# A change to a kernel

A Trainium2 kernel in raw Bass. Each change is traced through the code before it is run; then its result is given, and at the end why.

## The inputs

From the reference program:

~~~python
kernel_name = 'mk_adaln_d1_jaxref_r8_f7d8bc'
~~~

The reference program's inputs, by name, type and shape:

~~~text
L0_attn_x: float32 [16, 512, 128]
L0_attn_Win: float32 [128, 256]
L0_attn_bin_: float32 [256]
L0_attn_Bp: float32 [256, 16]
L0_attn_Cp: float32 [16, 256]
L0_attn_Dp: float32 [256]
L0_attn_Wout: float32 [256, 128]
L0_attn_bout: float32 [128]
L0_ffn_Wr: float32 [128, 8]
L0_ffn_br: float32 [8]
L0_ffn_W1: float32 [8, 128, 512]
L0_ffn_b1: float32 [8, 512]
L0_ffn_g1: float32 [8, 512]
L0_ffn_be1: float32 [8, 512]
L0_ffn_W2: float32 [8, 512, 128]
L0_ffn_b2: float32 [8, 128]
L0_ffn_g2: float32 [8, 128]
L0_ffn_be2: float32 [8, 128]
L0_c: float32 [16, 128]
L0_wmod: float32 [128, 768]
~~~

## The kernel

This version passes the check below. Parts that the changes do not touch are left out, as marked.

~~~python
from contextlib import ExitStack
import concourse.bass as bass
from concourse import mybir
def adaln_ssm_moe_kernel(nc, x_in, win_in, bin_in, bp_in, cp_in, dp_in, wout_in, bout_in, wr_in, br_in,
                         w1_in, b1_in, g1_in, be1_in, w2_in, b2_in, g2_in, be2_in, c_in, wmod_in, out):
    F32, F32R, BF16 = mybir.dt.float32, mybir.dt.float32r, mybir.dt.bfloat16
    I32, U32 = mybir.dt.int32, mybir.dt.uint32
    ALU = mybir.AluOpType
    ACT = mybir.ActivationFunctionType
    AX = mybir.AxisListType.X
    B, L, D = x_in.shape
    P = 128
    J = L // P
    T = B * L
    NT = T // P
    DI, NS = bp_in.shape
    CI = DI // P
    E, _, F = w1_in.shape
    CF = F // P
    TOPK = 2
    EPS = 1e-5
    DECAY = 0.9
    REGION = T + P
    EXPERT_TILES = TOPK * NT + E - 1
    SPARE = E * REGION
# ... lines 26 to 31 stand in the diff
    rows_d = nc.dram_tensor("expert_rows", (SPARE + NSPARE * P, ROW), F32, kind="Internal").ap()
    results_d = nc.dram_tensor("expert_results", (TOPK * T, D), F32, kind="Internal").ap()
    results_v = results_d.rearrange("(n p k) d -> p n (k d)", p=P, k=TOPK)
    sums_d = nc.dram_tensor("column_sums", (2, E, D), F32, kind="Internal").ap()
    gates_d = nc.dram_tensor("gate_b_rows", (1, B * D), F32, kind="Internal").ap()
    with ExitStack() as ctx:
        def sb(name, shape, dt=F32):
            return ctx.enter_context(nc.sbuf_tensor(name, shape, dt))
        def sem(name):
            return ctx.enter_context(nc.semaphore(name))
        bank = [ctx.enter_context(nc.psum_tensor(f"bank{n}", [P, 512], F32)) for n in range(8)]
        X = sb("X", [P, NT, D])
# ... lines 44 to 47 left out
        g2 = sb("g2", [P, E, D])
        be2 = sb("be2", [P, E, D])
# ... lines 50 to 56 left out
        wmod = sb("wmod", [P, 6 * D])
# ... lines 58 to 84 left out
        b1_parts = sb("b1_parts", [P, E, F], F32R)
        onesr = sb("onesr", [P, P], F32R)
        onesf = sb("onesf", [P, P])
        offs = sb("offs", [P, P], I32)
        ident = sb("ident", [P, P])
        before = sb("before", [P, P], BF16)
        ones = sb("ones", [P, P], BF16)
# ... lines 92 to 98 left out
        token = sb("token", [P, NT])
        padding = sb("padding", [P, ROW])
        lead = sb("lead", [P, NT])
        n1 = [sb(f"n1_{q}", [P, J, D]) for q in range(2)]
        h1T = [sb(f"h1T_{q}", [P, L]) for q in range(2)]
        xi = [sb(f"xi_{q}", [P, CI, L]) for q in range(2)]
# ... lines 105 to 111 left out
        hv = [sb(f"hv_{q}", [P, 2 * J]) for q in range(2)]
        rs = [sb(f"rs_{q}", [P, 2 * J]) for q in range(2)]
# ... lines 114 to 120 stand in the diff
        hot = [sb(f"hot_{q}", [P, J, TOPK, E]) for q in range(2)]
        hots = [sb(f"hots_{q}", [P, J, E], BF16) for q in range(2)]
        hotsum = [sb(f"hotsum_{q}", [P, E]) for q in range(2)]
# ... lines 124 to 130 stand in the diff
        nt_f = sb("nt_f", [P, E])
# ... lines 132 to 152 stand in the diff
        rT = h2T
        stf = [sb(f"stf_{q}", [P, 6]) for q in range(2)]
        mve = [sb(f"mve_{q}", [P, 2, 2]) for q in range(2)]
        sde = [sb(f"sde_{q}", [P, 2]) for q in range(2)]
        rse = [sb(f"rse_{q}", [P, 2]) for q in range(2)]
        v0 = [wmod[:, n * D:(n + 1) * D] for n in range(2)]
# ... lines 159 to 173 stand in the diff
        YGB = len(ygb)
        XL = B // 2
        x_loaded = [sem(f"x_loaded{n}") for n in range(XL)]
        small_loaded = sem("small_loaded")
        mod_loaded = sem("mod_loaded")
        w1_loaded = [sem(f"w1_loaded{q}") for q in range(2)]
        w2_loaded, gains_loaded, rows_loaded = (
            sem("w2_loaded"), sem("gains_loaded"), sem("rows_loaded"))
        b2_loaded = sem("b2_loaded")
        w1hi_ready, w1lo_ready = sem("w1hi_ready"), sem("w1lo_ready")
        spare_stored = sem("spare_stored")
        pool_consts = sem("pool_consts")
        dve_setup, act_setup, pe_setup = sem("dve_setup"), sem("act_setup"), sem("pe_setup")
        gb_stored, gb_loaded, b1_stored = sem("gb_stored"), sem("gb_loaded"), sem("b1_stored")
        (n1_ready, t1_done, h1T_ready, xi0_done, xi1_done, xi0_ready, xi1_ready, z_done, u_done, skip_ready,
         scan_ready, mix_ready, mix_done) = [sem(n) for n in (
             "n1_ready", "t1_done", "h1T_ready", "xi0_done", "xi1_done", "xi0_ready", "xi1_ready", "z_done",
             "u_done", "skip_ready", "scan_ready", "mix_ready", "mix_done")]
        (x1_ready, n2_ready, t2_done, h2T_ready, back_done, logit_done, rows_ready, logit_ready, best_ready,
         besti_ready, hot_ready, hots_ready, carry_ready, rank_done, place_ready, placed_ready, slot_ready,
         hotsum_ready, ids_ready) = [sem(n) for n in (
             "x1_ready", "n2_ready", "t2_done", "h2T_ready", "back_done", "logit_done", "rows_ready", "logit_ready",
             "best_ready", "besti_ready", "hot_ready", "hots_ready", "carry_ready", "rank_done", "place_ready",
             "placed_ready", "slot_ready", "hotsum_ready", "ids_ready")]
# ... lines 198 to 208 stand in the diff
             "t3_done", "h3hi_ready", "h3lo_ready", "h_done", "r_ready", "tr_done", "rT_ready", "y_done", "stf_ready", "v0_ready",
             "v_ready", "sty_ready", "vg_ready", "vs_ready", "y_ready", "target_ready")]
        mve_ready, sde_ready, rse_ready = sem("mve_ready"), sem("sde_ready"), sem("rse_ready")
        results_stored = [sem(f"results_stored{n}") for n in range(RESULTS)]
        gate_ready = sem("gate_ready")
        y01_loaded = [sem(f"y01_loaded{n}") for n in range(Y_SLOTS)]
        y0g_ready, ysum_ready, ygb_ready, osum_done, o_ready = (
            sem("y0g_ready"), sem("ysum_ready"), sem("ygb_ready"), sem("osum_done"), sem("o_ready"))
        out_stored = sem("out_stored")
        block = ctx.enter_context(nc.Block())
# ... lines 219 to 238 stand in the diff
                    return None
                _, values = nc.values_load_multi_w_load_instructions(
                    experts[0:1, bass.ds(start + -oldest % 4, count)], engines=(name,), min_val=0, max_val=E - 1,
                    skip_runtime_bounds_check_because="a count of experts, cut off at E - 1")
                return values
            def peeled(begin, end):
                start = max(begin + oldest, 0)
# ... lines 246 to 252 stand in the diff
                    step(turn * TURN + n, n, lambda k: loaded[k - oldest + n])
            peeled(LOOP2[1], LAST2 + 1)
        def wide(ap):
            return ap.rearrange("p (o d) -> p o d", o=1)
        def tiles(b):
            return bass.ds(b * J, J)
        @block.sync
        def _(sp):
# ... lines 261 to 278 left out
            def on_every_partition(src):
                return src.rearrange("(o e) d -> o e d", o=1).broadcast_to([P, E, D])
            def load_w1(n):
                if n >= 2:
                    sp.wait_ge(w1lo_ready, n - 1)
                sp.dma_start(w1_raw[n % 2], w1_in[n * W1E:(n + 1) * W1E].rearrange("e p f -> p e f")).then_inc(w1_loaded[n % 2], 16)
            load_w1(0)
            load_w1(1)
            sp.wait_ge(pool_consts, 7)
            sp.dma_start(b2_rows[0:1, :, :], b2_in.rearrange("(o e) d -> o e d", o=1)).then_inc(b2_loaded, 16)
            for n in range(2, XL):
# ... lines 290 to 297 stand in the diff
            sp.dma_start(sums_d, w2_sums).then_inc(sums_stored, 16)
            sp.wait_ge(sums_stored, 16)
            for to, row in ((c2[:], 0), (means[:, 0:E, :], 1)):
# ... lines 301 to 322 stand in the diff
                return sp.value_load(tile_row[0:1, bass.ds(i, 1)], min_val=0, max_val=SPARE + (NSPARE - 1) * P)
            def load_next(i, n):
                start = first_row(i)
                sp.wait_ge(t3_done, i + 1 - SLOTS)
                sp.wait_ge(target_ready, i + 1 - SLOTS)
                load_rows(i, n, start)
            for n in range(SLOTS):
                load_rows(n, n, starts[n])
# ... lines 331 to 337 stand in the diff
                load_next(i, i % SLOTS)
            for n in range(RESULTS):
                sp.wait_ge(results_stored[n], 16 * ((EXPERT_TILES + RESULTS - 1 - n) // RESULTS))
            def load_results(b, n):
                sp.dma_start(y01[n], results_v[:, tiles(b), :]).then_inc(y01_loaded[n], 16)
            def store_out(b):
                sp.wait_ge(o_ready, b + 1)
                sp.dma_start(out_v[:, tiles(b), :], X[:, tiles(b), :]).then_inc(out_stored, 16)
# ... lines 346 to 356 left out
        @block.gpsimd
        def _(pool):
# ... lines 359 to 370 stand in the diff
                PIECES = 4
                width = F // PIECES
                for m in range(PIECES):
                    cut = slice(m * width, (m + 1) * width)
                    nc.gpsimd.tensor_copy(W1hi[:, part, cut], w1_raw[n % 2][:, :, cut]).then_inc(w1hi_ready, 1)
                for m in range(PIECES):
                    cut = slice(m * width, (m + 1) * width)
# ... lines 378 to 402 stand in the diff
                pool.wait_ge(y_ready, i + 1)
                pool.nop(nofuse=True)
# ... lines 405 to 408 left out
            pool.wait_ge(rows_loaded, 32)
            pool.wait_ge(table_ready, 1)
            def turn_of_results(turn, count, first):
                _, expert = nc.values_load_multi_w_load_instructions(
                    pool_experts[0:1, bass.ds(turn * TURN, count)], engines=(mybir.EngineType.Pool,), min_val=0,
# ... lines 414 to 422 stand in the diff
            store_results(EXPERT_TILES - 1, (EXPERT_TILES - 1) % TURN)
        @block.scalar
        def _(act):
            act.wait_ge(mod_loaded, 32)
            nc.scalar.activation(c_act[:], c_sb[:], ACT.Silu).then_inc(act_setup, 1)
            def split_b1():
                act.wait_ge(gains_loaded, 48)
                act.wait_ge(dve_setup, SETUP_PADDING)
                nc.scalar.activation(b1hi[:], b1f[:], ACT.Copy).then_inc(act_setup, 1)
                nc.scalar.activation(onesr[:], onesf[:], ACT.Copy).then_inc(act_setup, 1)
            def normalise(b, dst, x_tiles, rs_, nm_, ready):
                for j in range(J):
                    ins = nc.scalar.activation(dst[:, j:j + 1, :], X[:, bass.ds(b * J + j, 1), :], ACT.Identity,
# ... lines 436 to 442 stand in the diff
                if on(s, B):
                    act.wait_ge(xi0_done, s + 1)
                    nc.scalar.activation(xi[q][:, 0, :], bank[1][:], ACT.Silu, bias=bcol[:, 0:1]).then_inc(xi0_ready, 1)
                    act.wait_ge(xi1_done, s + 1)
                    nc.scalar.activation(xi[q][:, 1, :], bank[2][:], ACT.Silu, bias=bcol[:, 1:2]).then_inc(xi1_ready, 1)
                if on(s - 2, B):
                    act.wait_ge(t2_done, s - 1)
                    nc.scalar.activation(h2T[q][:], bank[6][:], ACT.Identity, bias=mod[:, 3, bass.ds(s - 2, 1)],
                                         scale=mod[:, 4, bass.ds(s - 2, 1)]).then_inc(h2T_ready, 1)
                if on(s + 1, B):
                    act.wait_ge(nm_ready, s + 2)
                    normalise(s + 1, n1[1 - q], J, rs[1 - q], nm[1 - q], n1_ready)
                if on(s, B):
                    act.wait_ge(u_done, s + 1)
                    nc.scalar.activation(skip[q][:], bank[4][:], ACT.Identity, bias=ga_bout[:, bass.ds(s, 1)],
                                         scale=mod[:, 2, bass.ds(s, 1)]).then_inc(skip_ready, 1)
                if isinstance(s, int) and s == -1:
                    act.wait_ge(dve_setup, SETUP_GB)
                if on(s + 1, B):
                    act.wait_ge(t1_done, s + 2)
                    nc.scalar.activation(h1T[1 - q][:], bank[0][:], ACT.Identity, bias=mod[:, 0, bass.ds(s + 1, 1)],
# ... lines 464 to 479 stand in the diff
                if on(s + 1, EXPERT_TILES):
                    act.wait_ge(t3_done, s + 2)
                    nc.scalar.activation(h3hi[1 - q][:], bank[7 - q][:, 0:P], ACT.Copy).then_inc(h3hi_ready, 1)
# ... lines 483 to 490 left out
                if on(s - 1, EXPERT_TILES):
                    act.wait_ge(tr_done, s)
                    nc.scalar.activation(rT[1 - q][:], bank[3 * q][:], ACT.Copy).then_inc(rT_ready, 1)
# ... lines 494 to 507 stand in the diff
                if not first:
                    act.wait_ge(ysum_ready, b - 1)
                for j in range(J):
                    ins = nc.scalar.activation(y0g[q][:, j, :], y01[n][:, j, 0:D], ACT.Copy,
                                               scale=gate[:, 0, bass.ds(b * J + j, 1)])
# ... lines 513 to 529 left out
        def _(dve):
# ... lines 531 to 535 left out
            dve.wait_ge(pool_consts, 6)
            vec.tensor_scalar(ident[:], offs[:], 0.0, None, ALU.is_equal)
            vec.tensor_scalar(before[:], offs[:], 0.0, None, ALU.is_gt)
# ... lines 539 to 545 stand in the diff
            vec.memset(eps[:], EPS)
            mark(vec.memset(padding[:], 0.0))
# ... lines 548 to 571 left out
            def gains_setup():
# ... lines 573 to 576 left out
                assert done[0] == SETUP_SUMS
# ... lines 578 to 596 stand in the diff
                if on(c, B):
                    dve.wait_ge(logit_done, c + 1)
                    vec.tensor_tensor(logit[p][:], bank[7][:, 0:J * E].rearrange("p (j e) -> p j e", j=J),
                                      br[:].rearrange("p (o e) -> p o e", o=1).broadcast_to([P, J, E]),
                                      ALU.add).then_inc(logit_ready, 1)
# ... lines 602 to 625 left out
                if on(c, B):
                    dve.wait_ge(besti_ready, c + 1)
                    vec.tensor_tensor(
                        hot[p][:], iota_e[:].rearrange("p (a b e) -> p a b e", a=1, b=1).broadcast_to([P, J, TOPK, E]),
# ... lines 630 to 641 stand in the diff
                    vec.tensor_tensor(xa, xa, bank[5][:].rearrange("p (j d) -> p j d", j=J), ALU.add).then_inc(x1_ready, 1)
                if on(a, B):
                    dve.wait_ge(x1_ready, s)
# ... lines 645 to 675 left out
                if any_norm:
# ... lines 677 to 681 left out
                    vec.tensor_scalar(rs[q][:, both].bitcast(I32), ve[q][:, both].bitcast(I32), -0.5, float(0x5F3759DF),
                                      ALU.mult, ALU.add).then_inc(guess_ready, 1)
                square(0)
                times_v(0)
# ... lines 686 to 691 stand in the diff
                square(1)
                if on(c, B):
                    dve.wait_ge(hotsum_ready, c + 1)
                    vec.tensor_tensor(carry[:], carry[:], hotsum[p][:], ALU.add).then_inc(carry_ready, 1)
                times_v(1)
                if on(c, B):
                    dve.wait_ge(place_ready, c + 1)
                    vec.tensor_tensor(placed[p][:], hot[p][:],
                                      place[p][:].rearrange("p j (o e) -> p j o e", o=1).broadcast_to([P, J, TOPK, E]),
                                      ALU.mult).then_inc(placed_ready, 1)
                refine(1)
                square(2)
# ... lines 704 to 710 stand in the diff
                    dve.wait_ge(newton[2][2], s + 3)
                    vec.scalar_tensor_tensor(nm[q][:, both], mv[q][:, both, 0], -1.0, rs[q][:, both], ALU.mult,
                                             ALU.mult).then_inc(nm_ready, 1)
# ... lines 714 to 721 left out
                if isinstance(s, int) and s == 1:
                    dve.wait_ge(sums_done, 1)
                    dve.wait_ge(b2_loaded, 16)
                    for half in range(2):
                        part = slice(half * E // 2, (half + 1) * E // 2)
# ... lines 727 to 733 stand in the diff
            dve.wait_ge(pe_setup, 3)
            mark(vec.tensor_tensor(cpT[:], bank[3][:, 0:CI * NS].rearrange("p (c s) -> p c s", c=CI), bp[:], ALU.mult))
# ... lines 736 to 738 left out
            for ch in range(CI):
                vec.tensor_scalar(wz[:, ch, :], wout[:, ch, :], ccol[:, ch:ch + 1], None, ALU.mult)
# ... lines 741 to 775 stand in the diff
                    dve.wait_ge(results_stored[n % RESULTS], (i - SLOTS - n % RESULTS) * (16 // RESULTS) + 16)
                vec.scalar_tensor_tensor(target[n][:], hrow[n][:, D + 1:D + 2], tile_e[:, bass.ds(i, 1)],
                                         hrow[n][:, D:D + 1], ALU.not_equal, ALU.add).then_inc(target_ready, 1)
            def expert_step(s, n, expert):
# ... lines 780 to 813 left out
                if on(s - 1, EXPERT_TILES):
                    dve.wait_ge(stf_ready, s)
                    dve.nop(nofuse=True)
# ... lines 817 to 822 stand in the diff
            def sums(b, n, first):
# ... lines 824 to 840 left out
        def _(pe):
            mm, tr = nc.tensor.matmul, nc.tensor.transpose
# ... lines 843 to 866 left out
            def transpose_batch(to, of):
# ... lines 868 to 874 stand in the diff
                    mm(bank[1][:], win[:, 0:P], h1T[q][:], start=True, stop=True).then_inc(xi0_done, 1)
                    mm(bank[2][:], win[:, P:2 * P], h1T[q][:], start=True, stop=True).then_inc(xi1_done, 1)
# ... lines 877 to 879 left out
                if on(s - 2, B):
# ... lines 881 to 883 left out
                    if on(s - 3, B):
                        pe.wait_ge(rows_ready, s - 2)
                    transpose_batch(6, lambda j: n2[q][:, j, :]).then_inc(t2_done, 1)
# ... lines 887 to 892 stand in the diff
                           start=False, stop=False)
                    if on(s - 4, B):
                        pe.wait_ge(carry_ready, s - 3)
# ... lines 896 to 909 left out
                if on(s - 2, B):
                    pe.wait_ge(h2T_ready, s - 1)
                    if on(s - 3, B):
                        pe.wait_ge(place_ready, s - 2)
# ... lines 914 to 919 left out
                if isinstance(s, int) and s == 0:
# ... lines 921 to 930 stand in the diff
            pe.wait_ge(table_ready, 1)
            def expert_step(s, n, expert):
                q, p = n % 2, 1 - n % 2
                if on(s + 1, EXPERT_TILES):
                    row_slot = (n + 1) % SLOTS
                    pe.wait_ge(hrow_loaded[row_slot], (s + 1 + SLOTS - row_slot) * (16 // SLOTS))
                    tr(bank[6 + p][:, 0:P], hrow[row_slot][:, 0:D], ident[:]).then_inc(t3_done, 1)
# ... lines 938 to 952 left out
                if on(s - 2, EXPERT_TILES):
# ... lines 954 to 958 left out
                    for ch in range(CF):
# ... lines 960 to 965 stand in the diff
                if not first:
# ... lines 967 to 969 left out
                mm(acc, ident[:], ygb[n % YGB][:], start=False, stop=True).then_inc(osum_done, 1)
# ... lines 971 to 996 left out
~~~

## The check

Each version is built for the chip and then run in the instruction-level simulator with its race detector on. The run must end, and the outputs must be finite and agree with the reference within bounds. A version can fail by a data race, a semaphore race, a deadlock, NaN or inf, wrong values, a read of memory that it has not written, or a refusal by the build. The simulator fills memory that was never written with NaN and refuses most reads of bytes that still belong to an earlier tile.

## Change 1, to the kernel above

~~~diff
--- before.py
+++ after.py
@@ -26,6 +26,10 @@
     NSPARE = EXPERT_TILES - TOPK * NT
     ROW = D + 2
     NOWHERE = 65536.0
+    ROUND1_BATCHES = 10
+    ROUND1 = (ROUND1_BATCHES * J * TOPK * P - E * (P - 1)) // P
+    ROUND2 = EXPERT_TILES - ROUND1
+    assert ROUND1 % 8 == 0 and max(ROUND1, ROUND2) <= P
     assert D == P and B % 8 == 0 and E * CF == 4 * J * TOPK
     x_v = x_in.rearrange("b l d -> (b l) d").rearrange("(n p) d -> p n d", p=P)
     out_v = out.rearrange("b l d -> (b l) d").rearrange("(n p) d -> p n d", p=P)
@@ -114,7 +118,8 @@
         nm = [sb(f"nm_{q}", [P, 2 * J]) for q in range(2)]
         n2 = [sb(f"n2_{q}", [P, J, D]) for q in range(2)]
         h2T = [sb(f"h2T_{q}", [P, L]) for q in range(2)]
-        rows = [sb(f"rows_{q}", [P, J, ROW]) for q in range(2)]
+        RING = 4
+        rows = [sb(f"rows_{k}", [P, J, ROW]) for k in range(RING)]
         logit = [sb(f"logit_{q}", [P, J, E]) for q in range(2)]
         best = [sb(f"best_{q}", [P, J, 8]) for q in range(2)]
         besti = [sb(f"besti_{q}", [P, J, 8], U32) for q in range(2)]
@@ -124,7 +129,7 @@
         carry = sb("carry", [P, E], BF16)
         place = [sb(f"place_{q}", [P, J, E]) for q in range(2)]
         placed = [sb(f"placed_{q}", [P, J, TOPK, E]) for q in range(2)]
-        slot = [sb(f"slot_{q}", [P, J, TOPK], I32) for q in range(2)]
+        slot = [sb(f"slot_{k}", [P, J, TOPK], I32) for k in range(RING)]
         cnt = sb("cnt", [P, E])
         cnt_i = sb("cnt_i", [P, E], I32)
         nt_i = sb("nt_i", [P, E], I32)
@@ -132,21 +137,24 @@
         ends = sb("ends", [P, E])
         ones_e = sb("ones_e", [P, E])
         jump = sb("jump", [P, E])
-        it_i = sb("it_i", [P, EXPERT_TILES], I32)
-        it_f = sb("it_f", [P, EXPERT_TILES])
-        past = sb("past", [P, E, EXPERT_TILES])
-        hop = sb("hop", [P, E, EXPERT_TILES])
         W1E = 2
-        w1_raw = [t[:].rearrange("p e i -> p (e i)")[:, 0:W1E * F].rearrange("p (e f) -> p e f", e=W1E)
-                  for t in (past, hop)]
+        w1_raw = [t[:].rearrange("p e d -> p (e d)").rearrange("p (e f) -> p e f", e=W1E) for t in (g2, be2)]
+        own_tile = sb("own_tile", [P, 1])
+        own_e = sb("own_e", [P, 1])
+        own_hop = sb("own_hop", [P, 1])
+        own_row = sb("own_row", [P, 1])
+        past = sb("past", [P, E])
+        hop = sb("hop", [P, E])
+        full = sb("full", [P, E])
+        done1 = sb("done1", [P, E + 1])
+        spread = sb("spread", [P, 2, P])
         tile_e = sb("tile_e", [P, EXPERT_TILES])
-        tile_hop = sb("tile_hop", [P, EXPERT_TILES])
         pe_experts = sb("pe_experts", [P, 4 + EXPERT_TILES], I32)
         dve_experts = sb("dve_experts", [P, 4 + EXPERT_TILES], I32)
         pool_experts = sb("pool_experts", [P, EXPERT_TILES], I32)
         tile_row = sb("tile_row", [P, EXPERT_TILES], I32)
-        SLOTS = 2 * J
-        hrow = [rows[n // J][:, n % J, :] for n in range(SLOTS)]
+        SLOTS = 8
+        hrow = [sb(f"hrow_{n}", [P, ROW])[:] for n in range(SLOTS)]
         h3hi = [sb(f"h3hi_{q}", [P, P], F32R) for q in range(2)]
         h3lo = [sb(f"h3lo_{q}", [P, P], F32R) for q in range(2)]
         r = h1T
@@ -159,15 +167,18 @@
         v = [sb(f"v_{q}", [P, D]) for q in range(2)]
         sty = [sb(f"sty_{q}", [P, 6]) for q in range(2)]
         vg = [sb(f"vg_{q}", [P, D]) for q in range(2)]
-        vs = [wmod[:, (2 + n) * D:(3 + n) * D] for n in range(2)]
+        VS = 8
+        vs = [wmod[:, (2 + n) * D:(3 + n) * D] for n in range(4)] + [sb(f"vs_{n}", [P, D])[:] for n in range(4, VS)]
         RESULTS = 4
         y = [sb(f"y_{q}", [P, D]) for q in range(RESULTS)]
         target = [sb(f"target_{n}", [P, 1], I32) for n in range(8)]
         gate = sb("gate", [P, TOPK, NT])
+        COUNTS = slice(2 * J * E, 2 * J * E + E)
         Y_SLOTS = 8
         y01 = [t[:, 0:J * TOPK * D].rearrange("p (j k) -> p j k", j=J) for t in (
             [W2[:].rearrange("p e d -> p (e d)")[:, n * J * TOPK * D:(n + 1) * J * TOPK * D] for n in range(4)] +
-            [t[:].rearrange("p c l -> p (c l)") for t in xi] + [t[:].rearrange("p e i -> p (e i)") for t in (past, hop)])]
+            [t[:].rearrange("p c l -> p (c l)") for t in xi] +
+            [b1_parts[:].bitcast(F32).rearrange("p e f -> p (e f)")[:, n * J * TOPK * D:(n + 1) * J * TOPK * D] for n in range(2)])]
         y0g = n1
         ysum = n2
         ygb = [t[:, :].rearrange("p (j d) -> p j d", j=J) for t in scan + skip]
@@ -198,11 +209,12 @@
         mv_ready, ve_ready, guess_ready, nm_ready = [sem(n) for n in ("mv_ready", "ve_ready", "guess_ready", "nm_ready")]
         newton = [[sem(f"{what}{n}_ready") for what in ("sq", "hv", "rs")] for n in range(3)]
         stats_ready, first_stats_ready = sem("stats_ready"), sem("first_stats_ready")
-        rows_stored = [sem(f"rows_stored{q}") for q in range(2)]
+        rows_stored = [sem(f"rows_stored{k}") for k in range(RING)]
         sums_done, sums_copied, sums_stored, sums_loaded, w2_ready = (
             sem("sums_done"), sem("sums_copied"), sem("sums_stored"), sem("sums_loaded"), sem("w2_ready"))
-        count_done, table_step, table_ready, padding_stored = (
-            sem("count_done"), sem("table_step"), sem("table_ready"), sem("padding_stored"))
+        count_done, counts_ready, table_step, spread_ready, spread_done, table_ready, padding_stored = (
+            sem("count_done"), sem("counts_ready"), sem("table_step"), sem("spread_ready"), sem("spread_done"),
+            sem("table_ready"), sem("padding_stored"))
         hrow_loaded = [sem(f"hrow_loaded{n}") for n in range(SLOTS)]
         (t3_done, h3hi_ready, h3lo_ready, h_done, r_ready, tr_done, rT_ready, y_done, stf_ready, v0_ready, v_ready, sty_ready,
          vg_ready, vs_ready, y_ready, target_ready) = [sem(n) for n in (
@@ -219,20 +231,17 @@
         PER = 16 * J * TOPK
         def on(i, n):
             return not isinstance(i, int) or 0 <= i < n
-        FIRST1, LOOP1, LAST1 = -2, (6, B - 2), B + 2
+        FIRST1, LAST1 = -2, B + 2
         TURN = 8
-        FIRST2, LOOP2, LAST2 = -1, (8, (EXPERT_TILES - 2) // TURN * TURN), EXPERT_TILES + 5
-        assert B % 2 == 0 and E == B // 2
+        FIRST2, LOOP2, LAST2 = -1, (2 * TURN, (EXPERT_TILES - 2) // TURN * TURN), EXPERT_TILES + 5
+        assert B % RING == 0 and E == B // 2
+        def stored(b, k):
+            return (b - k) * (PER // RING)
         def norms(s):
             return slice(0 if on(s - 1, EXPERT_TILES) else 1, 2 if on(s - 4, EXPERT_TILES) else 1)
-        def run(engine, step, first, loop, last):
-            for s in range(first, loop[0]):
-                step(s, s % 2, s // 2)
-            with engine.Fori(loop[0] // 2, loop[1] // 2) as pair:
-                step(pair * 2, 0, pair)
-                step(pair * 2 + 1, 1, pair)
-            for s in range(loop[1], last + 1):
-                step(s, s % 2, s // 2)
+        def run(step, first):
+            for s in range(first, LAST1 + 1):
+                step(s, s % 2, s // 2, s % RING)
         def run_tiles(engine, step, name=None, experts=None, oldest=0):
             def load(start, count):
                 if experts is None:
@@ -246,7 +255,8 @@
                 loaded = load(start, min(end + oldest + 2, EXPERT_TILES) - start)
                 for s in range(begin, end):
                     step(s, s % TURN, lambda k: loaded[s + k - start])
-            peeled(FIRST2, LOOP2[0])
+            peeled(FIRST2, TURN)
+            peeled(TURN, LOOP2[0])
             with engine.Fori(LOOP2[0] // TURN, LOOP2[1] // TURN) as turn:
                 loaded = load(turn * TURN + oldest, TURN + 2)
                 for n in range(TURN):
@@ -290,8 +300,6 @@
                 sp.dma_start(X[:, n * NX:(n + 1) * NX, :], x_v[:, n * NX:(n + 1) * NX, :]).then_inc(x_loaded[n], 16)
             for n in range(2, E // W1E):
                 load_w1(n)
-            sp.dma_start(g2[:], on_every_partition(g2_in)).then_inc(rows_loaded, 16)
-            sp.dma_start(be2[:], on_every_partition(be2_in)).then_inc(rows_loaded, 16)
             sp.wait_ge(dve_setup, SETUP_GB)
             sp.dma_start(gates_d.rearrange("o (b d) -> (o b) d", b=B), gb_raw[:]).then_inc(gb_stored, 16)
             sp.wait_ge(sums_copied, 1)
@@ -301,22 +309,19 @@
                 sp.dma_start(to, sums_d[row:row + 1].broadcast_to([P, E, D])).then_inc(sums_loaded, 16)
             sp.wait_ge(dve_setup, SETUP_END)
             sp.wait_ge(act_setup, 2)
-            sp.wait_ge(pool_consts, 8)
+            sp.wait_ge(pool_consts, 7)
             sp.dma_start(b1_parts[0:1, :, :].bitcast(F32), b1hi[:].bitcast(F32)).then_inc(b1_stored, 16)
             sp.dma_start(b1_parts[1:2, :, :].bitcast(F32), b1lo[:].bitcast(F32)).then_inc(b1_stored, 16)
             sp.wait_ge(dve_setup, SETUP_PADDING)
             for n in range(NSPARE):
                 sp.dma_start(rows_d[SPARE + n * P:SPARE + (n + 1) * P, :], padding[:]).then_inc(spare_stored, 16)
-            sp.wait_ge(table_step, 1)
-            for e in range(E):
-                n = sp.value_load(cnt_i[0:1, e:e + 1], min_val=0, max_val=T)
-                sp.dma_start(rows_d[bass.ds(n + e * REGION, P), :], padding[:]).then_inc(padding_stored, 16)
+            sp.wait_ge(w1lo_ready, E // W1E)
+            sp.dma_start(g2[:], on_every_partition(g2_in)).then_inc(rows_loaded, 16)
+            sp.dma_start(be2[:], on_every_partition(be2_in)).then_inc(rows_loaded, 16)
             sp.wait_ge(table_ready, 1)
             starts = [sp.value_load(tile_row[0:1, n:n + 1], min_val=0, max_val=SPARE + (NSPARE - 1) * P) for n in range(SLOTS)]
-            sp.wait_ge(spare_stored, 16 * NSPARE)
-            sp.wait_ge(padding_stored, 16 * E)
-            for q in range(2):
-                sp.wait_ge(rows_stored[q], 16 * J * TOPK * (B // 2))
+            for k in range(RING):
+                sp.wait_ge(rows_stored[k], stored((ROUND1_BATCHES + RING - 1 - k) // RING * RING + k, k))
             def load_rows(i, n, start):
                 sp.dma_start(hrow[n], rows_d[bass.ds(start, P), :]).then_inc(hrow_loaded[n], 16)
             def first_row(i):
@@ -331,7 +336,19 @@
             sp.wait_ge(gb_stored, 16)
             sp.wait_ge(w2_ready, B)
             sp.dma_start(gb_rows[:], gates_d.rearrange("o (b d) -> o b d", b=B).broadcast_to([P, B, D])).then_inc(gb_loaded, 16)
-            with sp.Fori(1, EXPERT_TILES // SLOTS) as turn:
+            sp.wait_ge(counts_ready, 1)
+            for e in range(E):
+                n = sp.value_load(cnt_i[0:1, e:e + 1], min_val=0, max_val=T)
+                sp.dma_start(rows_d[bass.ds(n + e * REGION, P), :], padding[:]).then_inc(padding_stored, 16)
+            with sp.Fori(1, ROUND1 // SLOTS) as turn:
+                for n in range(SLOTS):
+                    load_next(turn * SLOTS + n, n)
+            sp.wait_ge(table_ready, 2)
+            sp.wait_ge(spare_stored, 16 * NSPARE)
+            sp.wait_ge(padding_stored, 16 * E)
+            for k in range(RING):
+                sp.wait_ge(rows_stored[k], stored(B + k, k))
+            with sp.Fori(ROUND1 // SLOTS, EXPERT_TILES // SLOTS) as turn:
                 for n in range(SLOTS):
                     load_next(turn * SLOTS + n, n)
             for i in range(EXPERT_TILES // SLOTS * SLOTS, EXPERT_TILES):
@@ -359,12 +376,11 @@
             nc.gpsimd.iota(offs[:], pattern=[[1, P]], base=0, channel_multiplier=-1).then_inc(pool_consts, 1)
             nc.gpsimd.iota(iota_ei[:], pattern=[[1, E]], base=0, channel_multiplier=0).then_inc(pool_consts, 1)
             nc.gpsimd.iota(token_i[:], pattern=[[TOPK * P, NT]], base=0, channel_multiplier=TOPK).then_inc(pool_consts, 1)
-            nc.gpsimd.iota(it_i[:], pattern=[[1, EXPERT_TILES]], base=0, channel_multiplier=0).then_inc(pool_consts, 1)
             nc.gpsimd.memset(decay[:], DECAY).then_inc(pool_consts, 1)
             nc.gpsimd.memset(ones[:], 1.0).then_inc(pool_consts, 1)
             nc.gpsimd.memset(b2_rows, 0.0).then_inc(pool_consts, 1)
             nc.gpsimd.memset(b1_parts[:].bitcast(F32), 0.0).then_inc(pool_consts, 1)
-            pool.wait_ge(pool_consts, 8)
+            pool.wait_ge(pool_consts, 7)
             for n in range(E // W1E):
                 part = slice(n * W1E, (n + 1) * W1E)
                 pool.wait_ge(w1_loaded[n % 2], n // 2 * 16 + 16)
@@ -378,25 +394,31 @@
                     pool.wait_ge(w1hi_ready, n * PIECES + m + 1)
                     ins = nc.gpsimd.tensor_tensor(W1lo[:, part, cut], w1_raw[n % 2][:, :, cut], W1hi[:, part, cut], ALU.subtract)
                 ins.then_inc(w1lo_ready, 1)
-            def store_rows(b, q):
+            def rows_of(b):
                 pool.wait_ge(rows_ready, b + 1)
                 pool.wait_ge(ids_ready, b + 1)
                 pool.wait_ge(slot_ready, b + 1)
                 pool.nop(nofuse=True)
-                for j in range(J):
-                    for k in range(TOPK):
-                        nc.gpsimd.indirect_dma_start(
-                            out=rows_d, out_offset=bass.IndirectOffsetOnAxis(ap=slot[q][:, j, k:k + 1], axis=0),
-                            in_=rows[q][:, j, :], in_offset=None).then_inc(rows_stored[q], 16)
-            with pool.Fori(0, B - 1, 2) as b:
-                for q in range(2):
-                    store_rows(b + q, q)
+            def store_rows(q, n):
+                nc.gpsimd.indirect_dma_start(
+                    out=rows_d, out_offset=bass.IndirectOffsetOnAxis(ap=slot[q][:, n // TOPK, n % TOPK:n % TOPK + 1], axis=0),
+                    in_=rows[q][:, n // TOPK, :], in_offset=None).then_inc(rows_stored[q], 16)
+            def store_batch(b, q):
+                rows_of(b)
+                for n in range(J * TOPK):
+                    store_rows(q, n)
+            with pool.Fori(0, B // RING - 1) as four:
+                for k in range(RING):
+                    store_batch(four * RING + k, k)
+            for b in range(B - RING, B - 1):
+                store_batch(b, b % RING)
+            rows_of(B - 1)
             def add_shift(i, n, first, expert):
                 k = n % RESULTS
                 pool.wait_ge(vs_ready, i + 1)
                 if not first:
                     pool.wait_ge(results_stored[k], (i - k) * (16 // RESULTS))
-                nc.gpsimd.tensor_tensor(wide(y[k][:]), wide(vs[n % 2]), be2[:, bass.ds(expert, 1), :], ALU.add).then_inc(y_ready, 1)
+                nc.gpsimd.tensor_tensor(wide(y[k][:]), wide(vs[n % VS]), be2[:, bass.ds(expert, 1), :], ALU.add).then_inc(y_ready, 1)
             def store_results(i, n):
                 k = n % RESULTS
                 pool.wait_ge(target_ready, i + 1)
@@ -414,9 +436,13 @@
                     max_val=E - 1, skip_runtime_bounds_check_because="a count of experts, cut off at E - 1")
                 for n in range(count):
                     add_shift(turn * TURN + n, n, first and n < RESULTS, expert[n])
+                    if first:
+                        store_rows((B - 1) % RING, n)
                     if n > 0 or not first:
                         store_results(turn * TURN + n - 1, (n - 1) % TURN)
+            assert J * TOPK == TURN
             turn_of_results(0, TURN, True)
+            pool.wait_ge(table_ready, 2)
             with pool.Fori(1, EXPERT_TILES // TURN) as turn:
                 turn_of_results(turn, TURN, False)
             turn_of_results(EXPERT_TILES // TURN, EXPERT_TILES % TURN, False)
@@ -436,7 +462,7 @@
                                                bias=nm_[:, x_tiles + j:x_tiles + j + 1],
                                                scale=rs_[:, x_tiles + j:x_tiles + j + 1])
                 ins.then_inc(ready, 1)
-            def mixer_step(s, q, e):
+            def mixer_step(s, q, e, k):
                 if on(s - 2, B):
                     act.wait_ge(nm_ready, s + 2)
                     normalise(s - 2, n2[q], 0, rs[1 - q], nm[1 - q], n2_ready)
@@ -464,16 +490,14 @@
                                          scale=mod[:, 1, bass.ds(s + 1, 1)]).then_inc(h1T_ready, 1)
                 if on(s - 2, B):
                     act.wait_ge(back_done, s - 1)
-                    if on(s - 4, B):
-                        act.wait_ge(rows_stored[q], (s - 2 - q) * (PER // 2))
-                    nc.scalar.activation(rows[q][:, :, 0:D], bank[6][:].rearrange("p (j d) -> p j d", j=J),
+                    k2 = (k - 2) % RING
+                    if on(s - 2 - RING, B):
+                        act.wait_ge(rows_stored[k2], stored(s - 2, k2))
+                    nc.scalar.activation(rows[k2][:, :, 0:D], bank[6][:].rearrange("p (j d) -> p j d", j=J),
                                          ACT.Copy).then_inc(rows_ready, 1)
                 if isinstance(s, int) and s == -1:
                     split_b1()
-            run(act, mixer_step, FIRST1, LOOP1, LAST1)
-            act.wait_ge(ids_ready, B)
-            nc.scalar.activation(gate[:, 0, :], lead[:], ACT.Sigmoid)
-            nc.scalar.activation(gate[:, 1, :], lead[:], ACT.Sigmoid, scale=-1.0).then_inc(gate_ready, 1)
+            run(mixer_step, FIRST1)
             nc.scalar.activation(root_of_eps[:], eps[:], ACT.Sqrt)
             def expert_step(s, n, _):
                 q = n % 2
@@ -494,14 +518,17 @@
                 if on(s - 6, EXPERT_TILES):
                     act.wait_ge(vg_ready, s - 5)
                     act.wait_ge(rse_ready, s - 2)
-                    if on(s - 8, EXPERT_TILES):
-                        act.wait_ge(y_ready, s - 7)
-                    nc.scalar.activation(vs[q], vg[q][:], ACT.Copy, scale=rse[q][:, 1:2]).then_inc(vs_ready, 1)
+                    if on(s - 6 - VS, EXPERT_TILES):
+                        act.wait_ge(y_ready, s - 5 - VS)
+                    nc.scalar.activation(vs[(n - 6) % VS], vg[q][:], ACT.Copy, scale=rse[q][:, 1:2]).then_inc(vs_ready, 1)
                 if on(s - 1, EXPERT_TILES) or on(s - 4, EXPERT_TILES):
                     both = norms(s)
                     act.wait_ge(mve_ready, s)
                     nc.scalar.activation(sde[q][:, both], mve[q][:, both, 1], ACT.Sqrt, bias=eps[:]).then_inc(sde_ready, 1)
             run_tiles(act, expert_step)
+            act.wait_ge(ids_ready, B)
+            nc.scalar.activation(gate[:, 0, :], lead[:], ACT.Sigmoid)
+            nc.scalar.activation(gate[:, 1, :], lead[:], ACT.Sigmoid, scale=-1.0).then_inc(gate_ready, 1)
             def gate_first(b, n, loaded, first):
                 q = n % 2
                 act.wait_ge(y01_loaded[n], loaded)
@@ -539,7 +566,8 @@
             vec.tensor_copy(iota_e[:], iota_ei[:])
             vec.tensor_scalar(base_e[:], iota_ei[:], float(REGION), None, ALU.mult)
             vec.tensor_copy(token[:], token_i[:])
-            vec.tensor_copy(it_f[:], it_i[:])
+            vec.tensor_scalar(own_tile[:], offs[:, 0:1], -1.0, None, ALU.mult)
+            vec.memset(done1[:], 0.0)
             vec.memset(carry[:], 0.0)
             vec.memset(onesf[:], 1.0)
             vec.memset(ones_e[:], 1.0)
@@ -578,19 +606,61 @@
                 dve.wait_ge(act_setup, 2)
                 mark(vec.tensor_tensor(b1lo[:], b1f[:], b1hi[:], ALU.subtract))
                 assert done[0] == SETUP_END
-            def mixer_step(s, q, e):
+            ticks = [0]
+            def link(ins):
+                ins.then_inc(table_step, 1)
+                ticks[0] += 1
+                dve.wait_ge(table_step, ticks[0])
+            def spread_table(first_done):
+                link(vec.tensor_tensor_scan(ends[:], ones_e[:], nt_f[:], 0.0, ALU.mult, ALU.add))
+                vec.tensor_scalar(past[:], ends[:], own_tile[:], None, ALU.is_le)
+                link(vec.scalar_tensor_tensor(hop[:], ends[:], own_tile[:], jump[:], ALU.is_le, ALU.mult))
+                vec.tensor_reduce(own_e[:], past[:], axis=AX, op=ALU.add)
+                link(vec.tensor_reduce(own_hop[:], hop[:], axis=AX, op=ALU.add))
+                link(vec.scalar_tensor_tensor(own_row[:], own_tile[:], float(P), own_hop[:], ALU.mult, ALU.add))
+                if first_done is not None:
+                    link(vec.scalar_tensor_tensor(own_row[:], first_done, float(P), own_row[:], ALU.mult, ALU.add))
+                vec.tensor_scalar(spread[:, 0, :], ident[:], own_e[:], None, ALU.mult)
+                vec.tensor_scalar(spread[:, 1, :], ident[:], own_row[:], None, ALU.mult).then_inc(spread_ready, 1)
+            def round1_table():
+                dve.wait_ge(place_ready, ROUND1_BATCHES + 1)
+                link(vec.tensor_scalar(nt_i[:], cnt_i[:], P.bit_length() - 1, None, ALU.logical_shift_right))
+                link(vec.tensor_copy(nt_f[:], nt_i[:]))
+                vec.tensor_copy(full[:], nt_f[:])
+                link(vec.tensor_scalar(jump[:], nt_f[:], -float(P), float(REGION), ALU.mult, ALU.add))
+                spread_table(None)
+                link(vec.scalar_tensor_tensor(hop[:], full[:], float(ROUND1), ends[:], ALU.add, ALU.subtract))
+                link(vec.scalar_tensor_tensor(done1[:, 0:E], hop[:], 0.0, full[:], ALU.max, ALU.min))
+            def round2_table():
+                dve.wait_ge(count_done, 1)
+                vec.tensor_copy(cnt_i[:], bank[5][:, 0:E]).then_inc(counts_ready, 1)
+                link(vec.tensor_scalar(cnt[:], bank[5][:, 0:E], float(P - 1), None, ALU.add))
+                link(vec.tensor_copy(nt_i[:], cnt[:]))
+                link(vec.tensor_scalar(nt_i[:], nt_i[:], P.bit_length() - 1, None, ALU.logical_shift_right))
+                link(vec.tensor_copy(full[:], nt_i[:]))
+                vec.tensor_tensor(past[:], done1[:, 1:E + 1], done1[:, 0:E], ALU.subtract)
+                link(vec.tensor_tensor(nt_f[:], full[:], done1[:, 0:E], ALU.subtract))
+                link(vec.tensor_tensor(past[:], past[:], nt_f[:], ALU.subtract))
+                link(vec.tensor_scalar(jump[:], past[:], float(P), float(REGION), ALU.mult, ALU.add))
+                spread_table(done1[:, 0:1])
+            def write_table(of, begin, end):
+                tile_of, row_of = of[:, P:P + end - begin], of[:, 2 * P:2 * P + end - begin]
+                vec.tensor_copy(tile_e[:, begin:end], tile_of)
+                vec.tensor_scalar(pe_experts[:, 2 + begin:2 + end], tile_of, float(E - 1), None, ALU.min)
+                vec.tensor_scalar(pool_experts[:, begin:end], tile_of, float(E - 1), None, ALU.min)
+                vec.tensor_scalar(dve_experts[:, 1 + begin:1 + end], tile_of, float(E - 1), None, ALU.min)
+                vec.tensor_copy(tile_row[:, begin:end], row_of).then_inc(table_ready, 1)
+            def mixer_step(s, q, e, k):
                 p = 1 - q
                 both = slice(0 if on(s - 1, B) else J, 2 * J if on(s + 2, B) else J)
                 a, b, c = s - 1, s + 2, s - 3
+                k3 = (k - 3) % RING
                 any_norm = on(a, B) or on(b, B)
                 if on(a, B):
                     dve.wait_ge(z_done, s)
                     vec.tensor_tensor_scan(scan[p][:], decay[:], bank[3][:], 0.0, ALU.mult, ALU.add).then_inc(scan_ready, 1)
                 if on(b, B):
-                    if isinstance(b, int):
-                        for n in range(XL):
-                            if b * J * XL // NT == n or (b == LOOP1[0] + 1 and n > 0):
-                                dve.wait_ge(x_loaded[n], 16)
+                    dve.wait_ge(x_loaded[b * XL // B], 16)
                     for j in range(J):
                         ins = vec.bn_stats(st[q][:, J + j, :], X[:, bass.ds(b * J + j, 1), :])
                     ins.then_inc(first_stats_ready, 1)
@@ -630,12 +700,12 @@
                         besti[p][:, :, 0:TOPK].rearrange("p j (k o) -> p j k o", o=1).broadcast_to([P, J, TOPK, E]),
                         ALU.is_equal).then_inc(hot_ready, 1)
                     vec.tensor_tensor(lead[:, tiles(c)], best[p][:, :, 0], best[p][:, :, 1], ALU.subtract)
-                    if on(c - 2, B):
-                        dve.wait_ge(rows_stored[p], (c - p) * (PER // 2))
-                    vec.tensor_copy(rows[p][:, :, D], token[:, tiles(c)])
+                    if on(c - RING, B):
+                        dve.wait_ge(rows_stored[k3], stored(c, k3))
+                    vec.tensor_copy(rows[k3][:, :, D], token[:, tiles(c)])
                     dve.wait_ge(hot_ready, c + 1)
                     vec.tensor_tensor(hots[p][:], hot[p][:, :, 0, :], hot[p][:, :, 1, :], ALU.add).then_inc(hots_ready, 1)
-                    vec.tensor_copy(rows[p][:, :, D + 1], besti[p][:, :, 0]).then_inc(ids_ready, 1)
+                    vec.tensor_copy(rows[k3][:, :, D + 1], besti[p][:, :, 0]).then_inc(ids_ready, 1)
                 if on(a, B):
                     xa = X[:, tiles(a), :]
                     dve.wait_ge(mix_done, s)
@@ -686,6 +756,10 @@
                 refine(0)
                 if on(c, B):
                     dve.wait_ge(rank_done, c + 1)
+                    if isinstance(c, int) and c == ROUND1_BATCHES:
+                        vec.tensor_copy(cnt_i[:], bank[7][:, COUNTS])
+                    if isinstance(c, int) and c == ROUND1_BATCHES + 1:
+                        write_table(bank[7], 0, ROUND1)
                     vec.tensor_tensor(place[p][:], bank[7][:, J * E:2 * J * E].rearrange("p (j e) -> p j e", j=J),
                                       base_e[:].rearrange("p (o e) -> p o e", o=1).broadcast_to([P, J, E]),
                                       ALU.add).then_inc(place_ready, 1)
@@ -704,7 +778,7 @@
                 if on(c, B):
                     dve.wait_ge(placed_ready, c + 1)
                     with nc.allow_low_precision(reason="one whole number below 2**24 and zeros"):
-                        vec.tensor_reduce(slot[p][:], placed[p][:], axis=AX, op=ALU.add).then_inc(slot_ready, 1)
+                        vec.tensor_reduce(slot[k3][:], placed[p][:], axis=AX, op=ALU.add).then_inc(slot_ready, 1)
                 times_v(2)
                 refine(2)
                 if any_norm:
@@ -727,7 +801,9 @@
                         ins = vec.tensor_tensor(w2_sums[:, part, :], bank[6 + half][0:2, :].rearrange("k (e d) -> k e d", d=D),
                                                 b2_rows[:, part, :], ALU.add)
                     ins.then_inc(sums_copied, 1)
-            mixer_step(FIRST1, 0, FIRST1 // 2)
+                if isinstance(s, int) and c == ROUND1_BATCHES:
+                    round1_table()
+            mixer_step(FIRST1, 0, FIRST1 // 2, FIRST1 % RING)
             dve.wait_ge(dve_setup, SETUP_GB)
             dve.wait_ge(small_loaded, 16 * 9)
             vec.tensor_scalar(ga_bout[:], mod[:, 2, :], boutc[:], None, ALU.mult)
@@ -741,35 +817,11 @@
                 ins = vec.tensor_scalar(wu[:, ch, :], wout[:, ch, :], dcol[:, ch:ch + 1], None, ALU.mult)
             mark(ins)
             assert done[0] == SETUP_MIX
-            mixer_step(FIRST1 + 1, 1, (FIRST1 + 1) // 2)
+            mixer_step(FIRST1 + 1, 1, (FIRST1 + 1) // 2, (FIRST1 + 1) % RING)
             gains_setup()
-            run(dve, mixer_step, FIRST1 + 2, LOOP1, LAST1)
-            ticks = [0]
-            def link(ins):
-                ins.then_inc(table_step, 1)
-                ticks[0] += 1
-                dve.wait_ge(table_step, ticks[0])
-            dve.wait_ge(count_done, 1)
-            vec.tensor_copy(cnt_i[:], bank[7][:, 0:E])
-            link(vec.tensor_scalar(cnt[:], bank[7][:, 0:E], float(P - 1), None, ALU.add))
-            link(vec.tensor_copy(nt_i[:], cnt[:]))
-            link(vec.tensor_scalar(nt_i[:], nt_i[:], P.bit_length() - 1, None, ALU.logical_shift_right))
-            link(vec.tensor_copy(nt_f[:], nt_i[:]))
-            vec.tensor_scalar(jump[:], nt_f[:], -float(P), float(REGION), ALU.mult, ALU.add)
-            link(vec.tensor_tensor_scan(ends[:], ones_e[:], nt_f[:], 0.0, ALU.mult, ALU.add))
-            dve.wait_ge(w1lo_ready, E // W1E)
-            for e in range(E):
-                vec.tensor_scalar(past[:, e, :], it_f[:], ends[:, e:e + 1], None, ALU.is_ge)
-                ins = vec.tensor_scalar(hop[:, e, :], it_f[:], ends[:, e:e + 1], jump[:, e:e + 1], ALU.is_ge, ALU.mult)
-            link(ins)
-            vec.tensor_reduce(tile_e[:], past[:].rearrange("p e i -> p i e"), axis=AX, op=ALU.add)
-            link(vec.tensor_reduce(tile_hop[:], hop[:].rearrange("p e i -> p i e"), axis=AX, op=ALU.add))
-            vec.tensor_scalar(pe_experts[:, 2:2 + EXPERT_TILES], tile_e[:], float(E - 1), None, ALU.min)
-            vec.tensor_scalar(pool_experts[:], tile_e[:], float(E - 1), None, ALU.min)
-            vec.tensor_scalar(dve_experts[:, 1:1 + EXPERT_TILES], tile_e[:], float(E - 1), None, ALU.min)
-            vec.scalar_tensor_tensor(tile_row[:], it_f[:], float(P), tile_hop[:], ALU.mult, ALU.add).then_inc(table_ready, 1)
+            run(mixer_step, FIRST1 + 2)
+            dve.wait_ge(rows_loaded, 32)
             dve.wait_ge(table_ready, 1)
-            dve.wait_ge(rows_loaded, 32)
             def target_of(i, n, first):
                 dve.wait_ge(hrow_loaded[n], (i + SLOTS - n) * (16 // SLOTS))
                 if not first:
@@ -817,6 +869,12 @@
                     ins = vec.bn_aggr(mve[q][:, 0, :], stf[p][:])
                 if on(s - 1, EXPERT_TILES) or on(s - 4, EXPERT_TILES):
                     ins.then_inc(mve_ready, 1)
+                if isinstance(s, int) and s == 0:
+                    round2_table()
+                if isinstance(s, int) and s == 2:
+                    dve.wait_ge(spread_done, 2)
+                    write_table(bank[5], ROUND1, EXPERT_TILES)
+                    dve.wait_ge(table_ready, 2)
             run_tiles(dve, expert_step, mybir.EngineType.DVE, dve_experts, -5)
             dve.wait_ge(gate_ready, 1)
             dve.wait_ge(gb_loaded, 16)
@@ -868,7 +926,7 @@
                 for j in range(J):
                     ins = tr(bank[to][:, j * P:(j + 1) * P], of(j), ident[:])
                 return ins
-            def mixer_step(s, q, e):
+            def mixer_step(s, q, e, k):
                 p = 1 - q
                 if on(s, B):
                     pe.wait_ge(h1T_ready, s + 1)
@@ -887,6 +945,12 @@
                 if on(s - 3, B):
                     acc = bank[7][:, J * E:2 * J * E].rearrange("p (j e) -> p j e", j=J)
                     pe.wait_ge(hots_ready, s - 2)
+                    if isinstance(s, int) and s - 3 == ROUND1_BATCHES:
+                        pe.wait_ge(carry_ready, ROUND1_BATCHES)
+                        mm(bank[7][:, COUNTS], ones[:], carry[:], start=True, stop=True)
+                    if isinstance(s, int) and s - 3 == ROUND1_BATCHES + 1:
+                        pe.wait_ge(spread_ready, 1)
+                        mm(bank[7][:, P:3 * P], onesf[:], spread[:].rearrange("p t i -> p (t i)"), start=True, stop=True).then_inc(spread_done, 1)
                     mm(acc, before[:], hots[p][:], start=True, stop=False)
                     for j in range(J - 1):
                         mm(acc[:, j + 1:J, :], ones[:], hots[p][:, j:j + 1, :].broadcast_to([P, J - 1 - j, E]),
@@ -921,10 +985,12 @@
                     sums_of(range(E // 2))
                 if isinstance(s, int) and s == 1:
                     sums_of(range(E // 2, E))
-            run(pe, mixer_step, FIRST1, LOOP1, LAST1)
+            run(mixer_step, FIRST1)
             pe.wait_ge(carry_ready, B)
+            pe.wait_ge(x1_ready, B)
+            mm(bank[5][:, 0:E], ones[:], carry[:], start=True, stop=True).then_inc(count_done, 1)
             pe.wait_ge(place_ready, B)
-            mm(bank[7][:, 0:E], ones[:], carry[:], start=True, stop=True).then_inc(count_done, 1)
+            pe.wait_ge(rows_ready, B)
             pe.wait_ge(w2_ready, B)
             pe.wait_ge(w1lo_ready, E // W1E)
             pe.wait_ge(b1_stored, 32)
@@ -960,6 +1026,11 @@
                         ins = mm(acc, rT[q][:, ch * P:(ch + 1) * P], W2[:, bass.ds(e2 * CF + ch, 1), :],
                                  start=(ch == 0), stop=(ch == CF - 1))
                     ins.then_inc(y_done, 1)
+                if isinstance(s, int) and s == 1:
+                    pe.wait_ge(spread_ready, 2)
+                    mm(bank[5][:, P:3 * P], onesf[:], spread[:].rearrange("p t i -> p (t i)"), start=True, stop=True).then_inc(spread_done, 1)
+                if isinstance(s, int) and s == 2:
+                    pe.wait_ge(table_ready, 2)
             run_tiles(pe, expert_step, mybir.EngineType.PE, pe_experts, -2)
             def add_to_x(b, n, first):
                 acc = bank[n % YGB][:].rearrange("p (j d) -> p j d", j=J)
~~~

### Trace

1. Hunks in order.
   - Adds `ROUND1_BATCHES`, `ROUND1`, `ROUND2`.
   - `rows` and `slot` become rings of 4. `past`/`hop` shrink; `own_*`, `full`, `done1`, `spread` are new.
   - `w1_raw` moves onto `g2`/`be2`, `hrow` gets its own tensors, `vs` gets 8 slots, and the last two `y01` slots move onto `b1_parts`.
   - `rows_stored` goes from 2 to 4; `counts_ready`, `spread_ready`, `spread_done` are new.
   - `run` is unrolled; LOOP2 starts at 16.
   - SP: g2/be2 loads later, first tiles after ten batches, padding later, a second gate before tile 72.
   - Pool: `it_i` gone, the last batch's stores are interleaved in turn 0.
   - ACT: ring waits, VS waits, gate sigmoids moved after the tiles.
   - DVE: `round1_table`, `round2_table`, `write_table`.
   - PE: counts in bank 7 and bank 5, spread matmuls.

2. Sizes. `D == P`, a 512-column bank holding J*D, and `E * CF == 4*J*TOPK` give J=4 and E*CF=32. E=8, F=512, B=16 fit. Then NT=64, EXPERT_TILES=135, NSPARE=7. ROUND1 = (10240-1016)//128 = 72, which is 9*8; ROUND2=63. Both are at most 128.

3. Does removing `it_i` break `pool_consts`? The increments are now offs, iota_ei, token_i, decay, ones, b2_rows, b1_parts: 7. `dve.wait_ge(pool_consts, 6)` covers the first six. SP's unchanged 7 covers b2_rows and more. No wait asks for 8 now.

4. `w1_raw` in g2/be2: 1024 words equal W1E*F=1024. Could the g2 load overwrite raw weights? SP issues it after `sp.wait_ge(w1lo_ready, E // W1E)`, four chunks, and pool splits without needing anything later from SP. Pool and DVE both wait `rows_loaded, 32` before tiles. Closed.

5. Ring arithmetic. PER=128, so `stored(b,k)` is (b-k)*32, and each batch adds 8*16=128. Batch 4 in slot 0 waits for 128, batch 15 in slot 3 for 384: correct. ACT's `k2=(k-2)%4` at s=2 is 0; DVE's `k3` at s=3 is 0. The slot write follows DVE's ring wait in the same step. SP's first gate is 384, 384, 256, 256, which is batches 0 to 9. Could batch 12 fill slot 0's count early? Its DMAs follow ACT's wait for 384, so it cannot. The full gate is 512 for each k.

6. Pool trips: the Fori covers batches 0..11, the range 12..14, and batch 15 goes in turn 0 after `rows_of(B - 1)`. SP needs those stores only before tile 72. Tiles 0..7 are already being loaded by then, so no cycle forms there.

7. Bank 7. The count matmul at batch 10 follows `hots_ready`, hence DVE's logit read. `carry_ready >= 10` gives batches 0..9, and DVE's addition for batch 10 comes after `rank_done`. Columns 64:72 and 128:384 miss 0:64. Each `start=True` clears bits over the bank, as the Trainium skill's PSUM page states, but no accumulation group is open then. The ranks' own start follows. DVE reads counts and the table before `place_ready`, which gates the next logit matmul. The batch-11 wait for `spread_ready` is met from the end of DVE's step 13.

8. Round 1 numbers. `offs[:,0]` is -p, so `own_tile` is p. Row = 128t + sum(REGION-128*nt) over finished experts, the right region row. At least 72 full tiles exist. `done1` = clamp(full+72-ends, 0, full) is right. Reads stay below the ten-batch count; later scatters and the padding lie above it. Actual DRAM rows are disjoint.

9. Round 2. jump = REGION+128*(d[e+1]-d[e]-nt[e]); with 128*d[0] it telescopes to e*REGION+128*(d[e]+local tile). Past the last expert d[E]=0 gives SPARE. At least 56 real tiles remain, so the spare index is at most 62-56=6, inside NSPARE. Chained DVE operands each have a `link`; unlinked ones are followed by a linked one before use.

10. Bank 5. `x1_ready, B` puts the count matmul after DVE's last read of mix. DVE reads it at s=0, PE writes spread at s=1 after `spread_ready, 2`, DVE reads at s=2 after `spread_done, 2`, and PE waits `table_ready, 2` at the end of step 2. Whether tile work touches bank 5 before step 3 is in lines left out.

11. `table_ready, 1` formerly meant DVE had left the mixer. What replaces it for PE? `place_ready B` and `rows_ready B` free banks 7 and 6, `x1_ready` bank 5; banks 0 to 4 were evacuated before the mix inputs PE consumed. Expert loads before turn 8 read entries below 72 only; the peeled ranges end at 15. Table 2 is waited on by PE at s=2 and by pool before turn 1.

12. Could PE at s=2 deadlock with DVE? Its wait stands after `y_done` for tile 0, and DVE at s=2 needs nothing from PE's step 3 in the printed lines. SP waits `counts_ready`, set at DVE s=0, with eight tiles loaded. Closed.

13. `vs`: tile s-6 waits `y_ready >= s-13`, so tile s-14 is consumed; pool reads n%8, ACT writes (n-6)%8. wmod slices 2..5 do not meet v0. `y01` in b1_parts: 2*1024 of 4096 words, loaded after all results are stored.

14. Gate. ACT now writes `gate[:, 0, :]` and then soon reads it as `scale=gate[:, 0, ...]` in `gate_first`. The visible wait is `y01_loaded[n]`, which SP raises without regard to gate. The Trainium skill's Vector engine page reports stale reads when an operand another instruction just wrote feeds a scale with no semaphore, ScalarE included. Previously a whole tile loop of cross-engine waits lay between. Whether a `gate_ready` wait stands before the first call is in lines 513 on, left out; the printed function has none. This stays open.

15. Space: about 11.5 KiB added (rows, hrow, vs, spread) against about 10.3 KiB removed; small growth, total not formable. Five more semaphores leave the sum under the 256 on the core, of which some are reserved.

16. Weighing: tables, rings and gates trace clean. The riskiest new access is ACT's read of `gate` shortly after its own write, with no ordering line in print; a data race there is the leading failure if the unseen lines hold no wait. Next is bank 5 reuse, closed by `pe.wait_ge(table_ready, 2)` if tile work first reaches it at step 3. `DVE` waits `gate_ready` properly. No printed line shows a certain fault outside the gate question, so a pass is moderately favoured.

Verdict before the run: it passes the check (chance of passing: 62 in 100).

### Result

The version failed with a data race.

~~~text
RaceCondition: Single-core race (core 0)
READ(gate) without proper synchronization with prior op WRITE(gate) which is Activation instruction #1042, but this READ is only synchronized with Activation instructions through #1041.
Prior Instruction I-2550 : ACT Activation wait:S[ids_ready]>=16 out=[dt.float32@gate_set:[[128, 128], [1, 64]]] in=[dt.float32@lead_set:[[64, 128], [1, 64]], 0, 1, 0] func=ActivationFunctionType.Sigmoid 
Current Instruction I-2553 : ACT Activation wait:S[y01_loaded0]>=16 out=[dt.float32@n1_0_set:[[512, 128], [1, 128]]] in=[dt.float32@W2_set:[[4096, 128], [1, 128]], 0, dt.float32@gate_set:[[128, 128], [1, 1]], 0] func=ActivationFunctionType.Copy 
~~~

## Trying a fix

Step 14 found it: I-2550, instruction #1042, is the sigmoid into `gate[:, 0, :]`, and I-2553 is `gate_first` reading that scale after only `y01_loaded0`, synchronized through #1041. ACT itself must wait for `gate_ready`, which the second sigmoid already raises.

~~~diff
--- before.py
+++ after.py
@@ -530,4 +530,5 @@
             nc.scalar.activation(gate[:, 0, :], lead[:], ACT.Sigmoid)
             nc.scalar.activation(gate[:, 1, :], lead[:], ACT.Sigmoid, scale=-1.0).then_inc(gate_ready, 1)
+            act.wait_ge(gate_ready, 1)
             def gate_first(b, n, loaded, first):
                 q = n % 2
~~~

ACT completes both sigmoids in order, so `gate_ready` at 1 covers #1042 and every later `gate_first`. The count stays 1, so DVE's own wait still holds; the increment precedes the new wait on ACT and needs only `ids_ready`, so no cycle forms. No memory is added. The remaining risk is a fault in the closing sums, such as the `y01` slots in `b1_parts`, that the early stop hid; the tile loop had already been issued on ACT. Chance of passing: 85 in 100.

The patched version passed the check.

The pass confirms that the race is gone and that the check found no fault in the closing sums; the patched version was not run on a chip. The patch cures the fault by a real order and leaves the sigmoids where the change put them. "ACT itself must wait for `gate_ready`" is too strong: putting both sigmoids back before the tile loop would restore the old order.

## Why change 1 failed

The message sets the rule here: a read needs a wait or an explicit drain that covers the earlier write, even on one engine such as ACT. Before the move, the tile loop carried that order: ACT's writes of `vs`, issued after the sigmoids, raised `vs_ready`, which led through `y_ready` and `results_stored` to `y01_loaded`.

On a chip. Harm is unclear. The Vector engine page's stale `scale` was an accumulator output read by the next op; here another sigmoid and likely the result DMAs lie between, which guarantees nothing.

The trace in hindsight. Step 14 reached the exact pair and then left it open: "Whether a `gate_ready` wait stands before the first call is in lines 513 on, left out". Step 16 turned that doubt into a favoured pass.

The assumption was that an unseen wait might exist. The diff argues against it: it prints no new ACT wait on `gate_ready`, and in the old position the tile loop made such a wait unnecessary. The printed start of `gate_first` waits on `y01_loaded[n]`, and on `ysum_ready` only when not first. SP's chain to `y01_loaded` passes through `results_stored`, whose ACT work was all issued before the sigmoids.

Step 14 also leaned on the stale-read measurement without noting that the second sigmoid stands between this write and the read.

These recounted figures hold: the gates of 384, 384, 256, 256, the `stored` multiples of 32, and the five added semaphores. The sizes in step 15 do not hold as KiB: the added tensors come to 11,604 bytes per partition, about 11.3 KiB, and the removed ones to 10,260 bytes, about 10.0 KiB, so the growth is still small. The patched version passed, so no second fault showed.

To carry over. When a change moves an engine's write past the waits that used to cover it, check that some wait before the first read still depends on that write, or on an instruction of that engine that completes after it, directly or through other engines, or, where the read is on the same engine, that an explicit drain stands between the two. This check is needed also where the read is on the same engine.
